# A change to a kernel

A Trainium2 kernel in raw Bass. Each change is traced through the code before it is run; then its result is given, and at the end why.

## The inputs

The reference program's inputs, by name, type and shape:

~~~text
L0_attn_x: float32 [8, 512, 128]
L0_attn_input_norm_w: float32 [128]
L0_attn_ffn_norm_w: float32 [128]
L0_attn_in_proj_W: float32 [128, 512]
L0_attn_conv_W: float32 [4, 1, 256]
L0_attn_conv_b: float32 [256]
L0_attn_dt_W: float32 [256, 256]
L0_attn_dt_b: float32 [256]
L0_attn_B_W: float32 [256, 64]
L0_attn_C_W: float32 [256, 64]
L0_attn_A_log: float32 [64]
L0_attn_out_proj_W: float32 [256, 128]
L0_attn_gate_W: float32 [128, 256]
L0_attn_up_W: float32 [128, 256]
L0_attn_down_W: float32 [256, 128]
L0_ffn_k0: bool [256, 512]
L0_ffn_k1: bool [512, 512]
L0_ffn_k2: bool [512, 128]
L0_ffn_s0: float32 []
L0_ffn_s1: float32 []
L0_ffn_s2: float32 []
~~~

## The kernel

This version passes the check below. Parts that the changes do not touch are left out, as marked.

~~~python
from contextlib import ExitStack
import concourse.bass as bass
from concourse import mybir
F32 = mybir.dt.float32
BF16 = mybir.dt.bfloat16
U8 = mybir.dt.uint8
ALU = mybir.AluOpType
ACT = mybir.ActivationFunctionType
P = 128
EPS = 1e-5
DT_MIN, DT_MAX = 0.001, 0.1
def mamba_and_binary_mlp_block(nc: bass.Bass, x, norm_w, ffn_w, in_w, conv_w, conv_b, dt_w, dt_b, b_w, c_w,
                               a_log, out_w, gate_w, up_w, down_w, k0, k1, k2, s0, s1, s2, out):
    B, T, D = x.shape
    E = in_w.shape[1] // 2
    N = a_log.shape[0]
    I = gate_w.shape[1]
    H1, H2 = k0.shape[1], k1.shape[1]
    EH = E // P
    IH = I // P
    NJ = T // P
# ... lines 22 to 27 stand in the diff
    TC = 16
    NC = T // TC
    HALF = B // 2
    HQ = Q // 2
    HROW = P // 2
    PROWS = NP * NP * 2
    UROWS = NP * NP * HALF
# ... lines 35 to 38 left out
    STEPS = 2 * TC
    LAG = 3
    TS = 2
    NDEC = 6
# ... lines 43 to 49 left out
    GT = TG // TC
    GTOK = GT * P
    u_stage = nc.dram_tensor("u_stage", (B, NP, T, E), BF16, kind="Internal").ap()
    dt_stage = nc.dram_tensor("dt_stage", (2, T // TS, Q, TS, E), F32, kind="Internal").ap()
    b_stage = nc.dram_tensor("b_stage", (B, NP, NP, T, 2 * N), BF16, kind="Internal").ap()
    with ExitStack() as ctx:
        def sb(name, shape, dt=F32):
            return ctx.enter_context(nc.sbuf_tensor(name, shape, dt))
        def sem(name):
# ... lines 59 to 65 stand in the diff
        w_up = sb("w_up", [P, I])
        w_down = sb("w_down", [P, IH, D])
        nw_col = sb("nw_col", [P, 1])
        fw_col = sb("fw_col", [P, 1])
        cb_col = sb("cb_col", [P, EH])
        a_col = sb("a_col", [P, 3])
        s_col = sb("s_col", [P, 3])
        s_fold = sb("s_fold", [P, 2])
        silu_z = sb("silu_z", [P, EH, B, T])
# ... lines 75 to 86 stand in the diff
        x_first_loaded = sem("x_first_loaded")
        x_rest_loaded = sem("x_rest_loaded")
        def settle(eng):
            eng.wait_ge(weights, NWEIGHTS)
        def wait_all(eng, waits):
            settle(eng)
            for s, v in waits:
# ... lines 94 to 151 stand in the diff
            stats = pb("stats", [P, 2, NJ, 6])
# ... lines 153 to 159 stand in the diff
            u_tok = pb("u_tok", [P, NJ, E])
            u_rest = pb("u_rest", [P, NJ, E])
            b_tok = pb("b_tok", [P, NJ, N])
            b_rest = pb("b_rest", [P, NJ, N])
            u_parts = pb("u_parts", [P, 2, NP, NJ, E], BF16)
            b_parts = pb("b_parts", [P, 2, NP, NJ, 2 * N], BF16)
            names = ("stats_ready moments_ready rms_ready normed_ready normed_t_ready n_feat_ready "
# ... lines 167 to 173 stand in the diff
                def run(q, bb):
                    def at(stage, d):
                        sq, sbb = q + (bb + d) // 2, (bb + d) % 2
# ... lines 177 to 202 stand in the diff
                        sp.dma_start(dt_stage[bb, :, q].rearrange("(p c) s e -> p c (s e)", s=TS, p=P),
                                     dt_tok[:, bb].rearrange("p (c s) e -> p c (s e)", s=TS)
                                     ).then_inc(S[f"dt_stored{bb}"], 16)
                        for parts, stage, i0, i1, ready in (
                                [(u_parts, u_stage[n], 0, 2, "u_mid_ready")]
                                + [(b_parts, b_stage[n, i], 0, NP, "b_split") for i in range(NP)]
                                + [(u_parts, u_stage[n], 2, 3, "u_split")]):
                            wait_all(sp, [(S[ready], n + 1)])
                            sp.dma_start(stage[i0:i1].rearrange("i (p j) e -> p i (j e)", j=NJ),
                                         parts[:, bb, i0:i1].rearrange("p i j e -> p i (j e)")
# ... lines 213 to 227 stand in the diff
                        after(pool, "normed_ready", n, back=1)
                        var = mean_var[:, bb, :, 1]
                        steps = [
                            lambda: nc.gpsimd.tensor_tensor(nrm[:, 0], var, eps_t[:], ALU.add),
                            lambda: nc.gpsimd.tensor_tensor(nrm[:, 1], nrm[:, 0], mhalf[:], ALU.pow),
                            lambda: nc.gpsimd.tensor_tensor(nrm[:, 2], var, nrm[:, 1], ALU.mult),
# ... lines 234 to 240 left out
                        nc.gpsimd.tensor_tensor(nrm[:, 5], nrm[:, 4], nrm[:, 1], ALU.mult).then_inc(S["rms_ready"], 1)
# ... lines 242 to 247 left out
                    def first_rest(q, bb):
# ... lines 249 to 251 left out
                        nc.gpsimd.tensor_tensor(u_rest[:], u_tok[:], u_parts[:, bb, 0], ALU.subtract
                                                ).then_inc(S["u_r1_ready"], 1)
                    def second_rest(q, bb):
                        n = q * 2 + bb
                        after(pool, "u_mid_ready", n)
                        nc.gpsimd.tensor_tensor(u_parts[:, bb, 2], u_rest[:], u_parts[:, bb, 1], ALU.subtract
                                                ).then_inc(S["u_split"], 1)
                    def slot(at):
                        at(norms, 1)
                        at(first_rest, -2)
# ... lines 262 to 298 stand in the diff
                        if isinstance(n, int) and n == 0:
                            pe.wait_ge(weights, NWEIGHTS)
                        after(pe, "xc_ready", n)
                        after(pe, "v_ready", n, back=1)
                        for j in range(NJ):
                            for h in range(EH):
# ... lines 305 to 308 left out
                    def bc_products(q, bb):
                        n = q * 2 + bb
                        after(pe, "u_ready", n, back=1)
                        if isinstance(n, int) and n == 0:
                            pe.wait_ge(S["cb_placed"], 1)
                        for h in range(EH):
# ... lines 315 to 321 stand in the diff
                                ps[:, BT, j * P:(j + 1) * P],
                                cb_feat[:, bb, bass.ds(q, 1), j:T:NJ].rearrange("n o t -> n (o t)"), ident[:])
                        m.then_inc(S["b_proj_ready"], 1)
                        for j in range(NJ):
                            for h in range(EH):
                                m = nc.tensor.transpose(
                                    ps[:, XCT + j // 2, (j % 2) * E + h * P:(j % 2) * E + (h + 1) * P],
                                    xc_feat[:, bb, h, j:T:NJ], ident[:])
                        m.then_inc(S["xc_t_ready"], 1)
                    def slot(at):
                        at(dt_products, -1)
                        at(transpose_normed, 0)
# ... lines 334 to 349 stand in the diff
                        n = q * 2 + bb
                        after(act, "xc_t_ready", n, back=2)
                        for h in range(EH):
                            act.wait_ge(S["xc_proj_ready"], n * EH + h + 1)
# ... lines 354 to 363 stand in the diff
                        nc.scalar.copy(cb_feat[:, bb, bass.ds(q, 1), :].rearrange("p o t -> p (o t)"),
                                       ps[:, CB, :]).then_inc(S["c_ready"], 1)
                    def dt_exp(q, bb):
                        n = q * 2 + bb
                        after(act, "v_ready", n)
                        nc.scalar.activation(soft[:, 0], soft[:, 0], ACT.Exp).then_inc(S["exp_ready"], 1)
                    def dt_log(q, bb):
# ... lines 371 to 378 stand in the diff
                                                        ("b", b_tok, b_parts, "b_copied")):
                            after(act, ready, n)
                            nc.scalar.copy(half(kind, parts, bb, 0), tok[:]).then_inc(S[kind + "_hi_ready"], 1)
                    def half(kind, parts, bb, i):
# ... lines 383 to 388 stand in the diff
                    def slot(at):
                        at(first_parts, -2)
                        at(normed_to_sbuf, 0)
                        at(c_to_sbuf, -1)
                        at(dt_exp, -1)
                        at(second_parts, -2)
# ... lines 395 to 408 stand in the diff
                        after(dve, "stats_ready", n)
                        nc.vector.memset(wait_mark[:], 0.0)
# ... lines 411 to 418 stand in the diff
                        after(dve, "normed_t_ready", n, back=2)
                        for j in range(NJ):
                            m = nc.vector.tensor_scalar(normed[:, bb, j], token_tile(n, j), mean_var[:, bb, j, 0:1],
                                                        nrm[:, 5, j:j + 1], ALU.subtract, ALU.mult)
                        m.then_inc(S["normed_ready"], 1)
                    def dt_bias(q, bb):
                        n = q * 2 + bb
                        after(dve, "tok_proj_ready", n)
                        if isinstance(n, int) and n == 0:
                            dve.wait_ge(weights, NWEIGHTS)
# ... lines 429 to 433 left out
                    def b_to_sbuf(q, bb):
# ... lines 435 to 437 left out
                        nc.vector.tensor_copy(b_tok[:], ps[:, BT, :].rearrange("p (j n) -> p j n", j=NJ)[:, :, 1 - bb:P:2]
                                              ).then_inc(S["b_copied"], 1)
                    def exp_to_p(q, bb):
# ... lines 441 to 443 left out
                        nc.vector.tensor_scalar(soft[:, 1], soft[:, 0], 1.0, None, ALU.min).then_inc(S["w1_step"], 1)
                        dve.wait_ge(S["w1_step"], n + 1)
# ... lines 446 to 465 left out
                    def first_rests(q, bb):
# ... lines 467 to 469 left out
                        nc.vector.tensor_tensor(b_rest[:], b_tok[:], b_parts[:, bb, 0, :, bb:P:2], ALU.subtract
                                                ).then_inc(S["b_r1_ready"], 1)
# ... lines 472 to 486 left out
                    def prepare_scan():
                        dve.wait_ge(const_done, 1)
# ... lines 489 to 510 stand in the diff
            a_ready = sem("a_ready")
            x_in = pb("x_in", [P, GT, D])
            y_tok = pb("y_tok", [P, GT, E])
# ... lines 514 to 522 left out
            base = pb("base", [P, GT, D])
# ... lines 524 to 534 left out
            G = {n: sem(n) for n in names.split()}
# ... lines 536 to 555 left out
            def after(eng, name, g, per=1, back=0):
                if isinstance(g, int) and g - back < 0:
                    return
                eng.wait_ge(G[name], (g - back + 1) * per)
            def columns(ap, part, steps):
                n = ap.shape[-1] // len(steps)
# ... lines 562 to 569 stand in the diff
            self_decayed = [sem(f"self_decayed{p}") for p in range(Q // 2)]
            acc_decayed = sem("acc_decayed")
            self_input = sem("self_input")
            acc_state = sem("acc_state")
            self_state = [sem(f"self_state{p}") for p in range(Q // 2)]
            acc_copied = sem("acc_copied")
            contracted = sem("contracted")
            y_kept = sem("y_kept")
            c_placed = sem("c_placed")
            SELFP, FA, ACCP, YP, FB = 0, 2, 3, 6, 7
# ... lines 580 to 598 left out
            def wait_step(eng, s, t):
                if known(t) and t < 0:
                    return
                eng.wait_ge(s, t + 1)
            with nc.Block() as block:
                @block.sync
                def _(sp):
                    def load_dt(c, slot, waits):
                        wait_all(sp, waits)
                        for bb in range(2):
                            sp.dma_start(decay[bb:P:2, slot].rearrange("n q t e -> n (q t e)"),
# ... lines 610 to 640 stand in the diff
                        for j in range(GT):
                            sp.dma_start(x_in[:, j, :], x[:, bass.ds(g * TG + j * TC, TC), :]
                                         ).then_inc(G["f_x_loaded"], 16)
                    def store(g):
                        wait_all(sp, [(G["f_result"], g + 1)])
# ... lines 646 to 648 left out
                    def body(i, m, last=False):
                        t0 = i * STEPS
                        def next_dt(*done):
                            for k in done:
                                if not (last and k // TS + NDEC - 1 >= BTS):
                                    load_dt(i * BTS + k // TS + NDEC - 1, (m * BTS + k // TS - 1) % NDEC,
# ... lines 655 to 665 stand in the diff
                        next_dt(*range(8, 13, TS))
# ... lines 667 to 677 stand in the diff
                    with sp.Fori(1, (BODIES - 1) // CYCLE) as r:
                        for m in range(CYCLE):
# ... lines 680 to 683 left out
                    sp.wait_ge(G["f_stored"], 16 * GT * NG)
                @block.gpsimd
                def _(pool):
                    def decay_self(i, k, m):
                        t = i * STEPS + k
                        if k % 2 == 0:
                            pool.wait_ge(decay_ready, i * (STEPS // 2) + k // 2 + 1)
                        if known(t) and t == 0:
                            pool.wait_ge(start_zeroed, 1)
                        for p in range(HQ):
                            wait_step(pool, self_state[p], t - 1)
                            nc.gpsimd.tensor_tensor(decayed[:, p], decay[:, dec_slot(m, k), p, k % TS, :],
                                                    state[:, (k - 1) % RING, p * E:(p + 1) * E], ALU.mult
                                                    ).then_inc(self_decayed[p], 1)
                    def finish(g, k):
                        if k == K_RSTD_SUM:
                            after(pool, "f_mv_ready", g)
                            after(pool, "f_xn_ready", g, back=1)
                            nc.gpsimd.tensor_tensor(f_nrm[:, 0], f_mv[:, :, 1], eps_t[:, 0:GT], ALU.add
                                                    ).then_inc(G["f_rstd_sum"], 1)
                        if k == K_RSTD:
                            after(pool, "f_rstd_sum", g)
                            nc.gpsimd.tensor_tensor(f_nrm[:, 1], f_nrm[:, 0], mhalf[:, 0:GT], ALU.pow
                                                    ).then_inc(G["f_rstd_ready"], 1)
                        if k == K_RRMS_SUM:
                            after(pool, "f_sumsq_ready", g)
                            after(pool, "f_n2_ready", g, back=1)
                            nc.gpsimd.tensor_tensor(f_nrm[:, 2], sumsq[:], inv_d[:, 0:GT], ALU.mult
                                                    ).then_inc(G["f_mean_square"], 1)
                            after(pool, "f_mean_square", g)
                            nc.gpsimd.tensor_tensor(f_nrm[:, 2], f_nrm[:, 2], eps_t[:, 0:GT], ALU.add
                                                    ).then_inc(G["f_rrms_sum"], 1)
                        if k == K_RRMS:
                            after(pool, "f_rrms_sum", g)
                            nc.gpsimd.tensor_tensor(f_nrm[:, 3], f_nrm[:, 2], mhalf[:, 0:GT], ALU.pow
                                                    ).then_inc(G["f_rrms_ready"], 1)
                        if k == K_BASE:
                            after(pool, "f_x1_ready", g)
                            after(pool, "f_result", g, back=1)
                            nc.gpsimd.tensor_tensor(base[:], x_in[:], x1[:], ALU.add).then_inc(G["f_base"], 1)
                    def step(i, k, m, r):
                        decay_self(i, k, m)
                        finish_groups(finish, i, k)
                    chunks(pool, step)
                    finish_last(finish)
                @block.tensor
# ... lines 730 to 736 stand in the diff
                        return slice(f * HROW, f * HROW + UROWS)
                    def acc_matmul(m, k, p):
                        cb, kk = (k // TC) % 2, k % TC
                        return nc.tensor.matmul(ps[:, acc_bank(m, k), p * E:(p + 1) * E],
                                                b_rows[rows(1), cb, p, kk, :], moving[rows(1), cb, kk, :],
                                                start=False, stop=False, skip_group_check=True)
                    def self_matmul(k, p):
                        cb, kk = (k // TC) % 2, k % TC
                        return nc.tensor.matmul(ps[:, SELFP + k % 2, p * E:(p + 1) * E], b_rows[rows(0), cb, p, kk, :],
                                                moving[rows(0), cb, kk, :], start=True, stop=True)
                    def wait_chunk(i, k):
                        cb, kk = (k // TC) % 2, k % TC
                        if kk == 0:
                            pe.wait_ge(chunk_loaded[cb], (i + k // STEPS + 1) * (16 * LOADS))
                            pe.wait_ge(b_loaded[cb], (i + k // STEPS + 1) * (16 * Q))
# ... lines 752 to 756 left out
                    def products(i, k, m):
# ... lines 758 to 763 left out
                        for p in range(HQ):
                            acc = acc_matmul(m, k, p)
                            if p == HQ - 1:
                                acc.then_inc(acc_state, 1)
# ... lines 768 to 771 left out
                    def contract(i, k):
# ... lines 773 to 775 left out
                        cb, kk = (k // TC) % 2, k % TC
# ... lines 777 to 886 left out
                def _(act):
                    act.wait_ge(weights, NWEIGHTS)
                    nc.scalar.activation(a_col[:, 1:2], a_col[:, 0:1], ACT.Exp).then_inc(a_exp, 1)
                    act.wait_ge(a_exp, 1)
                    nc.scalar.mul(a_col[:, 2:3], a_col[:, 1:2], -1.0).then_inc(a_ready, 1)
                    act.wait_ge(a_ready, 1)
                    def exp_decay(i, k, m, r):
# ... lines 894 to 899 left out
                        pair = decay[:, slot, :, ts:ts + 2, :].rearrange("p q t e -> p q (t e)")
                        nc.scalar.activation(pair, pair, ACT.Exp, scale=a_col[:, 2:3]).then_inc(decay_ready, 1)
# ... lines 902 to 907 left out
                    def copy_state(i, k, m):
# ... lines 909 to 911 left out
                        act.wait_ge(acc_state, t + 2)
# ... lines 913 to 961 left out
                def _(dve):
                    nc.vector.memset(state[:, RING - 1, 0:SELF], 0.0).then_inc(start_zeroed, 1)
                    def step(i, k, m, r):
                        t = i * STEPS + k
                        if k % 2 == 0:
                            dve.wait_ge(decay_ready, i * (STEPS // 2) + k // 2 + 1)
                        dve.wait_ge(acc_state, t + 1)
# ... lines 969 to 986 left out
                    def binary_weights(k):
                        if k == 10:
                            dve.wait_ge(weights, NWEIGHTS)
                            nc.vector.tensor_scalar(s_fold[:], s_col[:, 1:3], 2.0, None, ALU.mult).then_inc(bin_step, 1)
                        if k == 12:
                            dve.wait_ge(bin_loaded, 16 * 3)
                            nc.vector.tensor_tensor(w0[:], k0_raw[:, 0, :], k0_raw[:, 1, :], ALU.subtract).then_inc(bin_step, 1)
                        if k == 14:
                            nc.vector.tensor_scalar(w2[:], k2_raw[:], 2.0, -1.0, ALU.mult, ALU.add).then_inc(bin_step, 1)
                        if k == 16:
                            dve.wait_ge(bin_step, 3)
                            nc.vector.tensor_scalar(w0[:], w0[:], 2.0, None, ALU.mult).then_inc(bin_ready, 1)
                        if k == 18:
                            nc.vector.tensor_scalar(w2[:], w2[:], s_fold[:, 1:2], None, ALU.mult).then_inc(bin_ready, 1)
                        if k == 20:
                            nc.vector.tensor_scalar(w1[:], k1_raw[:], 2.0, -1.0, ALU.mult, ALU.add).then_inc(bin_ready, 1)
                    def keep_y(chunk, g, cb):
                        dve.wait_ge(contracted, (chunk + 1) * TC)
                        after(dve, "f_y_t_ready", g, back=1)
                        nc.vector.tensor_copy(y_tok[:, cb], ps[:, YP, 0:E]).then_inc(y_kept, 1)
                    def finish(g, k):
# ... lines 1008 to 1062 left out
                        if k == K_HID:
# ... lines 1064 to 1066 left out
                            nc.vector.scalar_tensor_tensor(gate[:].rearrange("p h t -> p (h t)"),
                                                           gate[:].rearrange("p h t -> p (h t)"), 0.5, ps[:, FA, :],
                                                           ALU.mult, ALU.mult).then_inc(G["f_hid_ready"], 1)
# ... lines 1070 to 1120 left out
~~~

## The check

Each version is built for the chip and then run in the instruction-level simulator with its race detector on. The run must end, and the outputs must be finite and agree with the reference within bounds. A version can fail by a data race, a semaphore race, a deadlock, NaN or inf, wrong values, a read of memory that it has not written, or a refusal by the build. The simulator fills memory that was never written with NaN and refuses most reads of bytes that still belong to an earlier tile.

## Change 1, to the kernel above

~~~diff
--- before.py
+++ after.py
@@ -22,6 +22,7 @@
     NP = 3
     Q = B // 2
     TAPS = conv_w.shape[0]
+    XB = B // 2
     PAD_L = (TAPS - 1) // 2
     TPAD = T + TAPS - 1
     assert D == P and 2 * N == P and T % P == 0
@@ -59,7 +60,7 @@
             return ctx.enter_context(nc.semaphore(name))
         ps = ctx.enter_context(nc.psum_tensor("ps", [P, 8, 512], F32))
         ident = sb("ident", [P, P])
-        zero_w = sb("zero_w", [P, P])
+        zero_b = sb("zero_b", [P, E], BF16)
         mhalf = sb("mhalf", [P, NJ])
         w_out = sb("w_out", [P, EH, D])
         w_gate = sb("w_gate", [P, I])
@@ -75,12 +76,22 @@
         cb_feat = sb("cb_feat", [P, 2, Q, T])
         b_rows = sb("b_rows", [P, 2, HQ, TC, P], BF16)
         c_cols = sb("c_cols", [P, 2, Q, TC * 2 * TC])
+        moving = sb("moving", [P, 2, TC, E], BF16)
+        k0_raw = sb("k0_raw", [P, 2, H1], U8)
+        k1_raw = sb("k1_raw", [P, H1 // P, H2], U8)
+        k2_raw = sb("k2_raw", [P, H2 // P, D], U8)
         wait_mark = sb("wait_mark", [P, 1])
+        table_mark = sb("table_mark", [P, 1])
         inv_d = sb("inv_d", [P, NJ])
         eps_t = sb("eps_t", [P, NJ])
         parity = sb("parity", [P, 2])
         first_weights = sem("first_weights")
         weights = sem("weights")
+        bin_loaded = sem("bin_loaded")
+        chunk_loaded = [sem("chunk_loaded0"), sem("chunk_loaded1")]
+        b_loaded = [sem("b_loaded0"), sem("b_loaded1")]
+        rows_zeroed = sem("rows_zeroed")
+        const_set = sem("const_set")
         const_zero = sem("const_zero")
         const_done = sem("const_done")
         taps_ready = sem("taps_ready")
@@ -94,58 +105,50 @@
                 if not (isinstance(v, int) and v <= 0):
                     eng.wait_ge(s, v)
         c1 = ctx.enter_context(ExitStack())
-        x_tok = c1.enter_context(nc.sbuf_tensor("x_tok", [P, B, NJ, D], F32))
+        x_tok = c1.enter_context(nc.sbuf_tensor("x_tok", [P, XB, NJ, D], F32))
         w_in = c1.enter_context(nc.sbuf_tensor("w_in", [P, 2 * E], F32))
         w_tap = c1.enter_context(nc.sbuf_tensor("w_tap", [P, TAPS, E], F32))
         w_dt = c1.enter_context(nc.sbuf_tensor("w_dt", [P, EH, E], F32))
         cb_raw = c1.enter_context(nc.sbuf_tensor("cb_raw", [P, EH, 2, N], F32))
         w_cb = c1.enter_context(nc.sbuf_tensor("w_cb", [P, EH, 2, P], F32))
         dtb_bc = c1.enter_context(nc.sbuf_tensor("dtb_bc", [P, E], F32))
-        with ExitStack() as c0:
-            conv_bc = c0.enter_context(nc.sbuf_tensor("conv_bc", [P, TAPS, E], F32))
-            with nc.Block() as block:
-                first_loads = [
-                    (w_in[:], in_w),
-                    (conv_bc[:], conv_w.rearrange("k o e -> o k e").partition_broadcast(P).rearrange("p o k e -> p (o k) e")),
-                    (nw_col[:], norm_w.unsqueeze(1)),
-                ] + [(cb_col[:, h:h + 1], conv_b[h * P:(h + 1) * P].unsqueeze(1)) for h in range(EH)]
-                loads = [
-                    (w_dt[:], dt_w.rearrange("(h p) e -> p h e", p=P)),
-                    (cb_raw[:, :, 0], c_w.rearrange("(h p) n -> p h n", p=P)),
-                    (cb_raw[:, :, 1], b_w.rearrange("(h p) n -> p h n", p=P)),
-                    (dtb_bc[:], dt_b.partition_broadcast(P)),
-                    (w_out[:], out_w.rearrange("(h p) d -> p h d", p=P)),
-                    (w_gate[:], gate_w), (w_up[:], up_w), (w_down[:], down_w.rearrange("(h p) d -> p h d", p=P)),
-                    (fw_col[:], ffn_w.unsqueeze(1)),
-                    (a_col[0:P:2, 0:1], a_log.unsqueeze(1)), (a_col[1:P:2, 0:1], a_log.unsqueeze(1)),
-                    (s_col[:, 0:1], s0.partition_broadcast(P)), (s_col[:, 1:2], s1.partition_broadcast(P)),
-                    (s_col[:, 2:3], s2.partition_broadcast(P)),
-                ]
-                NFIRST = 16 * len(first_loads)
-                NWEIGHTS = 16 * len(loads)
-                tokens_in = x.rearrange("b (p j) d -> p b (j d)", j=NJ)
-                x_rows = x_tok[:].rearrange("p b j d -> p b (j d)")
-                @block.sync
-                def _(sp):
-                    sp.dma_start(x_rows[:, 0:2], tokens_in[:, 0:2]).then_inc(x_first_loaded, 16)
-                    for dst, src in first_loads:
-                        sp.dma_start(dst, src, allow_slow_non_contiguous=True).then_inc(first_weights, 16)
-                @block.gpsimd
-                def _(pool):
-                    nc.gpsimd.memset(ident[:], 0.0).then_inc(const_zero, 1)
-                    nc.gpsimd.memset(zero_w[:], 0.0)
-                    nc.gpsimd.memset(mhalf[:], -0.5)
-                    nc.gpsimd.memset(eps_t[:], EPS)
-                    nc.gpsimd.memset(inv_d[:], 1.0 / D)
-                    pool.wait_ge(const_zero, 1)
-                    nc.gpsimd.affine_select(out=ident[:], in_=ident[:], compare_op=ALU.not_equal, fill=1.0, base=0,
-                                            pattern=[[-1, P]], channel_multiplier=1).then_inc(const_done, 1)
-                @block.vector
-                def _(dve):
-                    dve.wait_ge(first_weights, NFIRST)
-                    for k in range(TAPS):
-                        tap = nc.vector.tensor_tensor(w_tap[:, k, :], w_in[:, 0:E], conv_bc[:, k, :], ALU.mult)
-                    tap.then_inc(taps_ready, 1)
+        conv_bc = c1.enter_context(nc.sbuf_tensor("conv_bc", [P, TAPS, E], F32))
+        first_loads = [
+            (w_in[:], in_w),
+            (conv_bc[:], conv_w.rearrange("k o e -> o k e").partition_broadcast(P).rearrange("p o k e -> p (o k) e")),
+            (nw_col[:], norm_w.unsqueeze(1)),
+        ] + [(cb_col[:, h:h + 1], conv_b[h * P:(h + 1) * P].unsqueeze(1)) for h in range(EH)]
+        loads = [
+            (w_dt[:], dt_w.rearrange("(h p) e -> p h e", p=P)),
+            (cb_raw[:, :, 0], c_w.rearrange("(h p) n -> p h n", p=P)),
+            (cb_raw[:, :, 1], b_w.rearrange("(h p) n -> p h n", p=P)),
+            (dtb_bc[:], dt_b.partition_broadcast(P)),
+            (w_out[:], out_w.rearrange("(h p) d -> p h d", p=P)),
+            (w_gate[:], gate_w), (w_up[:], up_w), (w_down[:], down_w.rearrange("(h p) d -> p h d", p=P)),
+            (fw_col[:], ffn_w.unsqueeze(1)),
+            (a_col[0:P:2, 0:1], a_log.unsqueeze(1)), (a_col[1:P:2, 0:1], a_log.unsqueeze(1)),
+            (s_col[:, 0:1], s0.partition_broadcast(P)), (s_col[:, 1:2], s1.partition_broadcast(P)),
+            (s_col[:, 2:3], s2.partition_broadcast(P)),
+        ]
+        NFIRST = 16 * len(first_loads)
+        NWEIGHTS = 16 * len(loads)
+        tokens_in = x.rearrange("b (p j) d -> p b (j d)", j=NJ)
+        x_rows = x_tok[:].rearrange("p b j d -> p b (j d)")
+        def load_u(sp, t, cb):
+            for f in range(2):
+                r0 = f * HROW
+                sp.dma_start(moving[r0:r0 + UROWS, cb].rearrange("r t e -> r (t e)"),
+                             u_stage[f * HALF:(f + 1) * HALF, :, bass.ds(t, TC), :]
+                             .rearrange("b i t e -> (b i) (t e)")
+                             .unsqueeze(1).broadcast_to([HALF * NP, NP, TC * E])
+                             ).then_inc(chunk_loaded[cb], 16)
+        def load_b(sp, t, cb, pairs):
+            for pair in pairs:
+                r0 = (pair // HQ) * HROW + (pair % HQ) * PROWS
+                sp.dma_start(b_rows[r0:r0 + PROWS, cb, pair % HQ].rearrange("r t n -> r (t n)"),
+                             b_stage[2 * pair:2 * pair + 2, :, :, bass.ds(t, TC), :]
+                             .rearrange("b i j t n -> (b i j) (t n)")
+                             ).then_inc(b_loaded[cb], 16)
         with c1:
             def pb(name, shape, dt=F32):
                 return c1.enter_context(nc.sbuf_tensor(name, shape, dt))
@@ -153,7 +156,7 @@
             mean_var = pb("mean_var", [P, 2, NJ, 2])
             nrm = pb("nrm", [P, 6, NJ])
             normed = pb("normed", [P, 2, NJ, D])
-            n_feat = pb("n_feat", [P, 2, TPAD])
+            n_feat = pb("n_feat", [P, B, TPAD])
             xc_feat = pb("xc_feat", [P, 2, EH, T])
             soft = pb("soft", [P, 3, NJ, E])
             dt_tok = pb("dt_tok", [P, 2, NJ, E])
@@ -167,7 +170,7 @@
                      "xc_proj_ready z_proj_ready xc_ready z_ready tok_proj_ready xc_t_ready b_proj_ready c_proj_ready c_ready "
                      "v_ready exp_ready p_ready ln_ready log_err_ready dt0_ready dt_ready u_ready "
                      "b_copied u_split b_split parts_stored0 parts_stored1 dt_stored0 dt_stored1 pads_ready nrm_step "
-                     "cb_placed u_hi_ready b_hi_ready u_r1_ready b_r1_ready u_mid_ready b_mid_ready w1_step")
+                     "b_zeroed cb_placed u_hi_ready b_hi_ready u_r1_ready b_r1_ready u_mid_ready b_mid_ready w1_step")
             S = {n: sem(n) for n in names.split()}
             STORES = 2 + NP
             def batches(eng, slot, filling=None):
@@ -177,26 +180,27 @@
                         if not isinstance(q, int) or 0 <= sq * 2 + sbb < B:
                             stage(sq, sbb)
                     slot(at)
-                for s in range(-1, 4):
+                for s in range(-1, B + 2):
                     run(s // 2, s % 2)
                     if s == 0 and filling is not None:
                         filling()
-                with eng.Fori(2, Q - 1) as q:
-                    for bb in range(2):
-                        run(q, bb)
-                for s in range(B - 2, B + 2):
-                    run(s // 2, s % 2)
             def after(eng, name, n, per=1, back=0):
                 if isinstance(n, int) and n - back < 0:
                     return
                 eng.wait_ge(S[name], (n - back + 1) * per)
             NRM, BT, XC, DTT, CB, XCT = 0, 1, 2, 4, 6, 6
+            ZB = (XC, NRM)
             with nc.Block() as block:
                 @block.sync
                 def _(sp):
+                    sp.dma_start(x_rows[:, 0:2], tokens_in[:, 0:2]).then_inc(x_first_loaded, 16)
+                    for dst, src in first_loads:
+                        sp.dma_start(dst, src, allow_slow_non_contiguous=True).then_inc(first_weights, 16)
                     for dst, src in loads:
                         sp.dma_start(dst, src, allow_slow_non_contiguous=True).then_inc(weights, 16)
-                    sp.dma_start(x_rows[:, 2:B], tokens_in[:, 2:B]).then_inc(x_rest_loaded, 16)
+                    sp.dma_start(x_rows[:, 2:XB], tokens_in[:, 2:XB]).then_inc(x_rest_loaded, 16)
+                    for dst, src in ((k0_raw, k0), (k1_raw, k1), (k2_raw, k2)):
+                        sp.dma_start(dst[:], src.rearrange("(h p) f -> p h f", p=P)).then_inc(bin_loaded, 16)
                     def store(q, bb):
                         n = q * 2 + bb
                         wait_all(sp, [(S["dt_ready"], n + 1)])
@@ -213,15 +217,33 @@
                                          ).then_inc(S[f"parts_stored{bb}"], 16)
                     for q in range(Q):
                         for bb in range(2):
+                            n = q * 2 + bb
+                            if n < B - XB and n % 2 == 0:
+                                sp.wait_ge(S["normed_ready"], n + 2)
+                                sp.dma_start(x_rows[:, n:n + 2], tokens_in[:, XB + n:XB + n + 2]
+                                             ).then_inc(x_rest_loaded, 16)
                             store(q, bb)
+                    sp.wait_ge(rows_zeroed, 2)
                     for bb in range(2):
                         sp.wait_ge(S[f"parts_stored{bb}"], Q * (16 * STORES))
+                    for cb in range(2):
+                        load_u(sp, cb * TC, cb)
+                        load_b(sp, cb * TC, cb, range(Q))
+                    for bb in range(2):
                         sp.wait_ge(S[f"dt_stored{bb}"], Q * 16)
                 @block.gpsimd
                 def _(pool):
+                    nc.gpsimd.memset(ident[:], 0.0).then_inc(const_zero, 1)
+                    nc.gpsimd.memset(mhalf[:], -0.5)
+                    nc.gpsimd.memset(inv_d[:], 1.0 / D)
+                    nc.gpsimd.memset(eps_t[:], EPS).then_inc(const_set, 1)
+                    pool.wait_ge(const_zero, 1)
+                    nc.gpsimd.affine_select(out=ident[:], in_=ident[:], compare_op=ALU.not_equal, fill=1.0, base=0,
+                                            pattern=[[-1, P]], channel_multiplier=1).then_inc(const_done, 1)
+                    nc.gpsimd.memset(zero_b[:], 0.0)
                     nc.gpsimd.memset(n_feat[:, :, 0:PAD_L], 0.0)
-                    nc.gpsimd.memset(n_feat[:, :, PAD_L + T:TPAD], 0.0)
-                    nc.gpsimd.memset(b_parts[:], 0.0).then_inc(S["pads_ready"], 1)
+                    nc.gpsimd.memset(n_feat[:, :, PAD_L + T:TPAD], 0.0).then_inc(S["pads_ready"], 1)
+                    pool.wait_ge(const_set, 1)
                     def norms(q, bb):
                         n = q * 2 + bb
                         after(pool, "moments_ready", n)
@@ -262,37 +284,46 @@
                         at(log_err, -1)
                         at(second_rest, -2)
                     def prepare_scan():
+                        nc.gpsimd.memset(b_parts[:], 0.0).then_inc(S["b_zeroed"], 1)
                         pool.wait_ge(weights, NWEIGHTS)
                         for bb in range(2):
                             for kind in range(2):
                                 m = nc.gpsimd.tensor_copy(w_cb[:, :, bb, (bb + kind) % 2:P:2], cb_raw[:, :, kind])
                         m.then_inc(S["cb_placed"], 1)
-                        nc.gpsimd.memset(b_rows[:, 0], 0.0)
+                        nc.gpsimd.memset(b_rows[:, 0], 0.0).then_inc(rows_zeroed, 1)
                     batches(pool, slot, prepare_scan)
                 @block.tensor
                 def _(pe):
                     pe.wait_ge(const_done, 1)
-                    pe.wait_ge(taps_ready, 1)
                     def transpose_normed(q, bb):
                         n = q * 2 + bb
                         after(pe, "normed_ready", n)
-                        after(pe, "z_ready", n, back=1)
+                        after(pe, "n_feat_ready", n, back=1)
                         for j in range(NJ):
                             m = nc.tensor.transpose(ps[:, NRM, j * P:(j + 1) * P], normed[:, bb, j], ident[:])
                         m.then_inc(S["normed_t_ready"], 1)
                     def project(q, bb):
                         n = q * 2 + bb
+                        if isinstance(n, int) and n == 0:
+                            pe.wait_ge(taps_ready, 1)
                         after(pe, "n_feat_ready", n)
                         after(pe, "xc_ready", n, back=1)
                         for h in range(EH):
                             for k in range(TAPS):
                                 m = nc.tensor.matmul(ps[:, XC + h, :], w_tap[:, k, h * P:(h + 1) * P],
-                                                     n_feat[:, bb, k:k + T], start=(k == 0), stop=(k == TAPS - 1))
+                                                     n_feat[:, bass.ds(n, 1), k:k + T].rearrange("d o t -> d (o t)"),
+                                                     start=(k == 0), stop=(k == TAPS - 1))
                             m.then_inc(S["xc_proj_ready"], 1)
-                        after(pe, "b_copied", n, back=1)
+                    def project_z(n):
+                        if n == 0:
+                            pe.wait_ge(S["xc_ready"], B)
+                        if n == 1:
+                            pe.wait_ge(S["b_copied"], B)
+                        if n >= 2:
+                            pe.wait_ge(S["z_ready"], n - 1)
                         for h in range(EH):
-                            m = nc.tensor.matmul(ps[:, NRM + h, :], w_in[:, E + h * P:E + (h + 1) * P],
-                                                 n_feat[:, bb, PAD_L:PAD_L + T], start=True, stop=True)
+                            m = nc.tensor.matmul(ps[:, ZB[n % 2] + h, :], w_in[:, E + h * P:E + (h + 1) * P],
+                                                 n_feat[:, n, PAD_L:PAD_L + T], start=True, stop=True)
                         m.then_inc(S["z_proj_ready"], 1)
                     def dt_products(q, bb):
                         n = q * 2 + bb
@@ -315,7 +346,7 @@
                             m = nc.tensor.matmul(ps[:, CB, :], w_cb[:, h, bb, :], xc_feat[:, bb, h, :],
                                                  start=(h == 0), stop=(h == EH - 1))
                         m.then_inc(S["c_proj_ready"], 1)
-                        after(pe, "z_ready", n)
+                        after(pe, "b_copied", n, back=1)
                         after(pe, "c_ready", n)
                         for j in range(NJ):
                             m = nc.tensor.transpose(
@@ -334,16 +365,19 @@
                         at(bc_products, -1)
                         at(project, 0)
                     batches(pe, slot)
+                    for n in range(B):
+                        project_z(n)
                 @block.scalar
                 def _(act):
+                    act.wait_ge(const_set, 1)
+                    nc.scalar.activation(table_mark[:], eps_t[:, 0:1], ACT.Silu)
                     act.wait_ge(first_weights, NFIRST)
                     act.wait_ge(S["pads_ready"], 1)
                     def normed_to_sbuf(q, bb):
                         n = q * 2 + bb
                         after(act, "normed_t_ready", n)
-                        after(act, "z_proj_ready", n, back=2)
                         nc.scalar.activation(
-                            n_feat[:, bb, PAD_L:PAD_L + T].rearrange("d (p j) -> d p j", j=NJ),
+                            n_feat[:, bass.ds(n, 1), PAD_L:PAD_L + T].rearrange("d o (p j) -> d (o p) j", j=NJ),
                             ps[:, NRM, :].rearrange("d (j p) -> d p j", j=NJ), ACT.Copy, scale=nw_col[:, 0:1]
                         ).then_inc(S["n_feat_ready"], 1)
                     def silus(q, bb):
@@ -354,10 +388,10 @@
                             m = nc.scalar.activation(xc_feat[:, bb, h, :], ps[:, XC + h, :], ACT.Silu,
                                                      bias=cb_col[:, h:h + 1])
                         m.then_inc(S["xc_ready"], 1)
-                        after(act, "z_proj_ready", n)
-                        m = nc.scalar.activation(silu_z[:, :, bass.ds(n, 1), :].rearrange("p h o t -> p h (o t)"),
-                                                 ps[:, NRM:NRM + EH, :], ACT.Silu)
-                        m.then_inc(S["z_ready"], 1)
+                    def silu_of_z(n):
+                        act.wait_ge(S["z_proj_ready"], n + 1)
+                        nc.scalar.activation(silu_z[:, :, n, :], ps[:, ZB[n % 2]:ZB[n % 2] + EH, :], ACT.Silu
+                                             ).then_inc(S["z_ready"], 1)
                     def c_to_sbuf(q, bb):
                         n = q * 2 + bb
                         after(act, "c_proj_ready", n)
@@ -371,8 +405,13 @@
                         n = q * 2 + bb
                         after(act, "p_ready", n)
                         nc.scalar.activation(soft[:, 0], soft[:, 1], ACT.Ln, bias=1.0).then_inc(S["ln_ready"], 1)
+                        if isinstance(n, int) and n == B - 1:
+                            for z in range(2):
+                                silu_of_z(z)
                     def first_parts(q, bb):
                         n = q * 2 + bb
+                        if isinstance(n, int) and n == 0:
+                            act.wait_ge(S["b_zeroed"], 1)
                         if not (isinstance(q, int) and q == 0):
                             act.wait_ge(S[f"parts_stored{bb}"], q * (16 * STORES))
                         for kind, tok, parts, ready in (("u", u_tok, u_parts, "u_ready"),
@@ -383,6 +422,8 @@
                         return parts[:, bb, i, :, bb:P:2] if kind == "b" else parts[:, bb, i]
                     def second_parts(q, bb):
                         n = q * 2 + bb
+                        if isinstance(n, int) and n == B - 1:
+                            silu_of_z(2)
                         for kind, rest, parts in (("u", u_rest, u_parts), ("b", b_rest, b_parts)):
                             after(act, kind + "_r1_ready", n)
                             nc.scalar.copy(half(kind, parts, bb, 1), rest[:]).then_inc(S[kind + "_mid_ready"], 1)
@@ -395,14 +436,16 @@
                         at(dt_log, -1)
                         at(silus, 0)
                     batches(act, slot)
+                    for z in range(3, B):
+                        silu_of_z(z)
                 @block.vector
                 def _(dve):
                     def moments(q, bb):
                         n = q * 2 + bb
-                        if not isinstance(n, int) or n < 2:
+                        if n < 2:
                             dve.wait_ge(x_first_loaded, 16)
-                        if not isinstance(n, int) or n >= 2:
-                            dve.wait_ge(x_rest_loaded, 16)
+                        else:
+                            dve.wait_ge(x_rest_loaded, n // 2 * 16)
                         for j in range(NJ):
                             m = nc.vector.bn_stats(stats[:, bb, j], token_tile(n, j))
                         m.then_inc(S["stats_ready"], 1)
@@ -411,8 +454,13 @@
                         for j in range(NJ):
                             m = nc.vector.bn_aggr(mean_var[:, bb, j], stats[:, bb, j])
                         m.then_inc(S["moments_ready"], 1)
+                        if isinstance(n, int) and n == 0:
+                            dve.wait_ge(first_weights, NFIRST)
+                            for k in range(TAPS):
+                                tap = nc.vector.tensor_tensor(w_tap[:, k, :], w_in[:, 0:E], conv_bc[:, k, :], ALU.mult)
+                            tap.then_inc(taps_ready, 1)
                     def token_tile(n, j):
-                        return x_tok[:, bass.ds(n, 1), j].rearrange("p o d -> p (o d)")
+                        return x_tok[:, n % XB, j]
                     def normalize(q, bb):
                         n = q * 2 + bb
                         after(dve, "rms_ready", n)
@@ -489,22 +537,17 @@
                         for bb in range(2):
                             nc.vector.tensor_reduce(parity[:, bb:bb + 1], ident[:, bb:P:2], mybir.AxisListType.X, ALU.add)
                         nc.vector.memset(c_cols[:], 0.0)
-                        nc.vector.memset(b_rows[:, 1], 0.0)
+                        nc.vector.memset(b_rows[:, 1], 0.0).then_inc(rows_zeroed, 1)
                     batches(dve, slot, prepare_scan)
         with ExitStack() as c2:
             def pb(name, shape, dt=F32):
                 return c2.enter_context(nc.sbuf_tensor(name, shape, dt))
-            moving = pb("moving", [P, 2, TC, E], BF16)
             decay = pb("decay", [P, NDEC, Q, TS, E])
             state = pb("state", [P, RING, QE])
             decayed = pb("decayed", [P, Q // 2, E])
-            k0_raw = pb("k0_raw", [P, 2, H1], U8)
-            k1_raw = pb("k1_raw", [P, H1 // P, H2], U8)
-            k2_raw = pb("k2_raw", [P, H2 // P, D], U8)
             w0 = pb("w0", [P, H1])
             w1 = pb("w1", [P, H1 // P, H2])
             w2 = pb("w2", [P, H2 // P, D])
-            bin_loaded = sem("bin_loaded")
             bin_step = sem("bin_step")
             bin_ready = sem("bin_ready")
             a_exp = sem("a_exp")
@@ -562,8 +605,6 @@
                 return ap[:, part * n:(part + 1) * n]
             def share(items, part, parts):
                 return items[part * len(items) // parts:(part + 1) * len(items) // parts]
-            chunk_loaded = [sem("chunk_loaded0"), sem("chunk_loaded1")]
-            b_loaded = [sem("b_loaded0"), sem("b_loaded1")]
             start_zeroed = sem("start_zeroed")
             dt_loaded = [sem(f"dt_loaded{j}") for j in range(NDEC)]
             decay_ready = sem("decay_ready")
@@ -610,31 +651,8 @@
                                          dt_stage[bb, bass.ds(c, 1)].rearrange("c q t e -> c (q t e)")
                                          .broadcast_to([N, Q * TS * E])
                                          ).then_inc(dt_loaded[slot], 16)
-                    def load_u(t, cb, waits):
-                        wait_all(sp, waits)
-                        for f in range(2):
-                            r0 = f * HROW
-                            sp.dma_start(moving[r0:r0 + UROWS, cb].rearrange("r t e -> r (t e)"),
-                                         u_stage[f * HALF:(f + 1) * HALF, :, bass.ds(t, TC), :]
-                                         .rearrange("b i t e -> (b i) (t e)")
-                                         .unsqueeze(1).broadcast_to([HALF * NP, NP, TC * E])
-                                         ).then_inc(chunk_loaded[cb], 16)
-                    def load_b(t, cb, pairs):
-                        for pair in pairs:
-                            r0 = (pair // HQ) * HROW + (pair % HQ) * PROWS
-                            sp.dma_start(b_rows[r0:r0 + PROWS, cb, pair % HQ].rearrange("r t n -> r (t n)"),
-                                         b_stage[2 * pair:2 * pair + 2, :, :, bass.ds(t, TC), :]
-                                         .rearrange("b i j t n -> (b i j) (t n)")
-                                         ).then_inc(b_loaded[cb], 16)
-                    load_dt(0, 0, [])
-                    load_u(0, 0, [])
-                    load_b(0, 0, range(Q))
-                    for c in range(1, NDEC):
+                    for c in range(NDEC):
                         load_dt(c, c, [])
-                    load_u(TC, 1, [])
-                    load_b(TC, 1, range(Q))
-                    for dst, src in ((k0_raw, k0), (k1_raw, k1), (k2_raw, k2)):
-                        sp.dma_start(dst[:], src.rearrange("(h p) f -> p h f", p=P)).then_inc(bin_loaded, 16)
                     def load_tokens(g):
                         if not (known(g) and g == 0):
                             wait_all(sp, [(G["f_base"], g)])
@@ -655,11 +673,12 @@
                                             [(self_state[1], t0 + k)])
                         first = known(i) and i == 0
                         if not first:
-                            load_u(t0 + TC, 1, [(acc_state, t0 + 1)])
-                            load_b(t0 + TC, 1, range(0, 2))
+                            wait_all(sp, [(acc_state, t0 + 1)])
+                            load_u(sp, t0 + TC, 1)
+                            load_b(sp, t0 + TC, 1, range(0, 2))
                         next_dt(*range(TS, 5, TS))
                         if not first:
-                            load_b(t0 + TC, 1, range(2, Q))
+                            load_b(sp, t0 + TC, 1, range(2, Q))
                         next_dt(*([6] if TS == 2 else []))
                         if not (known(i) and i < 2):
                             store(i - 2)
@@ -667,11 +686,12 @@
                         load_tokens(i)
                         next_dt(*range(12 + TS, 17, TS))
                         if not last:
-                            load_u(t0 + STEPS, 0, [(acc_state, t0 + TC + 1)])
-                            load_b(t0 + STEPS, 0, range(0, 2))
+                            wait_all(sp, [(acc_state, t0 + TC + 1)])
+                            load_u(sp, t0 + STEPS, 0)
+                            load_b(sp, t0 + STEPS, 0, range(0, 2))
                         next_dt(*range(16 + TS, 21, TS))
                         if not last:
-                            load_b(t0 + STEPS, 0, range(2, Q))
+                            load_b(sp, t0 + STEPS, 0, range(2, Q))
                         next_dt(*range(20 + TS, STEPS + 1, TS))
                     for i in range(3):
                         body(i, i)
@@ -730,7 +750,7 @@
                 def _(pe):
                     for f in range(NACC):
                         for h in range(2):
-                            m = nc.tensor.matmul(ps[:, ACCP + f, h * E:(h + 1) * E], zero_w[:, :], w_gate[:, 0:E],
+                            m = nc.tensor.matmul(ps[:, ACCP + f, h * E:(h + 1) * E], zero_b[:, 0:P], zero_b[:, 0:E],
                                                  start=(h == 0), stop=(h == 1), skip_group_check=True)
                     m.then_inc(acc_state, 1)
                     def rows(f):
~~~

### Trace

1. The diff in order, without judgement.
   - `XB = B // 2` is added. `zero_w` becomes `zero_b` (bf16).
   - `moving`, `k0_raw`, `k1_raw`, `k2_raw`, `bin_loaded`, `chunk_loaded` and `b_loaded` move to the outer scope. `table_mark`, `rows_zeroed` and `const_set` are new.
   - `x_tok` shrinks to XB batches. `conv_bc` lives through all of phase 1, and the first Block is merged into the second. `load_u` and `load_b` become shared.
   - `n_feat` grows to B slots; `b_zeroed` is added; `Fori` becomes a full unroll.
   - SP: first loads, binary loads, x reloads into slots 0:2 and 2:4, and the first u and b chunks.
   - Pool: constants, with the `b_parts` memset moved to `prepare_scan`.
   - PE: z products move to a tail, on banks `ZB = (XC, NRM)`. ACT: `silu_of_z`. DVE: taps inside `moments(0)`.
   - Phase 2: initial u, b and binary loads dropped; the zeroing matmul reads `zero_b`.

2. Sizes. `ps[:, XC + h, :]` takes T columns, so T=512 and NJ=4. Two E-wide blocks fill a bank in `XCT`, so E=256 and EH=2. `UROWS = 9*HALF` must fit 64 rows, and B=8 gives 36; Q=4, HQ=2, XB=4.

3. Does the unroll keep the trips? Before: s=-1..3, then q=2 (s=4,5), then s=6..9. After: `range(-1, B + 2)` is -1..9. The trips are identical, and n is now always an int, so `if n < 2` is legal.

4. Space in phase 1, bytes per partition, taking TAPS=4, I=256 and H1=H2=512.
   - Outer: ident 512, zero_b 512, four weights 4096, silu_z 32768, cb_feat 16384, b_rows 16384, c_cols 16384, moving 16384, raw bytes 3584, small ones about 112: 107120.
   - Phase weights: x_tok 8192, w_in 2048, w_tap 4096, w_dt 2048, cb_raw 1024, w_cb 2048, dtb_bc 1024, conv_bc 4096: 24576.
   - Work: stats, mean_var and nrm 352, normed 4096, n_feat 8*515*4=16480, xc_feat 8192, soft 12288, dt_tok 8192, u_tok and u_rest 8192, b_tok and b_rest 2048, u_parts 12288, b_parts 6144: 78272.
   - Sum 209968. The Trainium skill's SBUF page gives about 208 KiB usable, 212992. It fits by about 3 KiB. The tap count and H sizes are those of the inputs, but this is close. Phase 2 only has buffers moved between scopes and gains almost nothing.

5. Constants, with the old Block barrier gone. Pool now runs `pool.wait_ge(const_set, 1)` before `norms`. The increment sits on the `eps_t` memset, after `mhalf` and `inv_d`. The skill's GPSIMD page says each core starts N+1 after its own share of N, so completion of the last memset covers the earlier two. ACT waits `const_set` before reading `eps_t[:, 0:1]`, and nothing reads `table_mark`. PE waits `const_done`. `zero_b` is read only in the next Block.

6. Taps. DVE waits `first_weights` for all of NFIRST, then writes `w_tap`; PE waits `taps_ready` in `project(0)`. `w_in` for `project_z` is covered by the same chain. ACT waits `first_weights` itself for `nw_col` and `cb_col`. Can `moments(0)` block? It waits only on SP loads issued first, so no cycle forms.

7. `n_feat`. The dropped wait `z_proj_ready, back=2` guarded slot reuse; with `bass.ds(n, 1)` over 8 slots there is no reuse. The pads of all slots are set before `pads_ready`, which ACT waits on before any `n_feat_ready`, so `project` reads written pads.

8. `b_parts`. The memset now follows Pool slot 0. Its first other writer is `first_parts(0)` at s=2, which waits `b_zeroed`. DVE and `store` follow through `b_hi_ready` and `b_split`. Pool slot 0 needs only `moments(1)`, so the memset is reached.

9. PSUM in the steady part. Bank 0: `transpose_normed(n)` waits `n_feat_ready` for n-1, the only reader. Bank 1 now holds only BT: `bc_products(n)` waits `b_copied, back=1`, whose reader is DVE's copy. Banks 2 and 3 keep `xc_ready, back=1`. The removed z waits guarded z data that is no longer there.

10. PSUM in the tail.
    - z0 goes to banks 2,3 after `xc_ready >= 8`, so `silus(7)` has read them.
    - z1 goes to banks 0,1 after `b_copied >= 8`; bank 0's last reader was awaited through `n_feat_ready` in `project(7)`.
    - For n>=2, `z_ready >= n-1` means silu n-2 on the same banks is done: n=2 waits 1, n=7 waits 6.
    - Writer and reader always stand on different bank pairs.

11. Can the tail deadlock? At s=8 ACT does `c_to_sbuf(7)`, `dt_exp(7)`, `second_parts(6)`, Ln for 7, then silu 0 and 1. z1 needs `b_copied` 8, which needs `bc_products(7)`, which needs `c_ready(7)`, already issued. Reuse of `b_tok` needs the batch 6 copies, also earlier on ACT. The Ln increment precedes the silu wait, so DVE's `dt_and_u` is not held. At s=9, silu 2 needs z2, which needs `z_ready >= 1`, already met. The last trip, silu 7, needs z7, which needs silu 5. No cycle shows.

12. x reloads. SP at n=0 waits `normed_ready >= 2`, so both readers of slots 0:2 are done, then loads batches 4,5. At n=2 it waits 4 and loads 6,7 into 2:4. `n % XB` maps 4..7 to 0..3. DVE waits 16, 32, 48. Does SP block itself? `store(1)` needs slot 3, whose `moments(4)` needs the reload issued at n=0; `store(3)` needs slot 5, whose `moments(6)` needs the one issued at n=2 before `store(2)`. Both are in flight in time.

13. Can two loads be counted on `x_rest_loaded` at once? The skill's DMA page warns that two in-flight DMAs sharing a semaphore can meet a wait early. reload is issued after `normalize(1)` and the first wait is in `moments(2)`; whether both fall in DVE slot 1 the left-out list must say. If `moments(2)` comes before `normalize(1)`, the wait of 16 is met before the second DMA is issued; if not, the two may overlap. DVE's slot list is left out, so this stays open. Pool's own list begins with `at(norms, 1)`, which suggests the leading stage comes first.

14. Early chunk loads. SP waits `rows_zeroed >= 2` (Pool for `b_rows[:, 0]`, DVE for `[:, 1]`) and both `parts_stored` totals, Q*80, before reading `u_stage` and `b_stage`. All destinations are outer buffers, so transfers still in flight at the phase end hit no freed memory. PE waits the same chunk counts as before. Later reloads keep their `acc_state` waits through `wait_all`. `bin_loaded` still reaches 48 before DVE reads.

15. Zeroing matmul: both operands bf16, [128,128] and [128,256], fp32 into half a bank, `start` on h=0 only. The h=1 matmul finds clear bits and overwrites with 0. This is legal, and the former use of `w_gate` is gone.

16. Weighing. No printed line fails. The riskiest accesses are the reloads of `x_tok`, closed against readers by `sp.wait_ge(S["normed_ready"], n + 2)`; what remains is the shared count of step 13 and the narrow space of step 4. The forecast is a pass.

Verdict before the run: it passes the check (chance of passing: 74 in 100).

### Result

The version failed with a semaphore race.

~~~text
SemaphoreRace: SP (I-77) increments semaphore 113:x_rest_loaded from 16 to 32 and is not ordered after DVE (I-1052)'s wait for it >= 16, which can be met by SP (I-72) (incremented it to 16) and also by this update: on hardware the wait may pass after either.
~~~

## Trying a fix

Step 13 left this open. SP's update of `x_rest_loaded` from 16 to 32 is the n=0 reload, unordered against the DVE wait for 16, so `normalize(1)` likely precedes `moments(2)`. The n=2 reload repeats the slip, 32 to 48. Each must await the previous load.

~~~diff
--- before.py
+++ after.py
@@ -221,4 +221,5 @@
                             if n < B - XB and n % 2 == 0:
                                 sp.wait_ge(S["normed_ready"], n + 2)
+                                sp.wait_ge(x_rest_loaded, (n // 2 + 1) * 16)
                                 sp.dma_start(x_rows[:, n:n + 2], tokens_in[:, XB + n:XB + n + 2]
                                              ).then_inc(x_rest_loaded, 16)
~~~

SP waits for 16 before the n=0 reload and for 32 before the n=2 one, so each uncounted increment follows those that DVE's wait counts. Both awaited loads are already issued on SP and need nothing later, so no cycle arises. No space or semaphore is added. What remains is a second fault hidden behind the first, chiefly in the z tail, the early chunk loads or the phase change. Chance of passing: 82 in 100.

The patched version passed the check.

The run confirms that the added wait removes the race, in the simulator and not on a chip. It cures the fault, which lay in the n=0 reload alone. "The n=2 reload repeats the slip" was wrong. That reload is issued after `store(1)`, which waits for the `u_split` of `second_rest(1)`. In Pool's slot 3 `second_rest(1)` comes after `norms(4)`, which waits for `moments(4)`, and there DVE has already waited for 32. At n=2 the added wait only repeats an order that held without it. "Each must await the previous load" is too strong, since a semaphore per load would also do. DVE's list is left out, but the message settles the order that the try called likely: had `moments(2)` come before `normalize(1)`, the wait on `normed_ready` would have put the increment after DVE's wait for 16. The n=0 reload can no longer overlap the load before it, and stores queued behind the wait may be held back.

## Why change 1 failed

The rule: for a wait for at least a count, an increment that it did not count is safe if ordered after the wait, or after the increments it counted. It races only when ordered after neither.

In the original kernel one DMA incremented this semaphore, so no later increment existed. The change added two. The first, of the n=0 reload, was held by `normed_ready` alone, which there says that old tokens were read, not that the previous load has landed.

On a chip the ambiguity can matter: the Trainium skill's DMA page says that two DMAs in flight on one semaphore can fill a count between them before the earlier one has landed. `moments(2)` could then read rows of `x_tok` that had not arrived.

The trace in hindsight. Step 13 raised the right question on `x_rest_loaded` and named both orders, then leaned on Pool's `at(norms, 1)` for DVE's order. Pool's list says nothing of where DVE puts `normalize` against `moments`, and whether "both fall in DVE slot 1" rests on left-out lines too. The message shows that `normalize(1)` precedes `moments(2)`, so the order it guessed for these two was wrong. It tested only the first reload; the second is safe by the order that step 12 rightly saw, that `store(1)` needs slot 3 and with it `moments(4)`.

With the order unknown, the safe question was whether any printed line orders the reload after the first load. `sp.wait_ge(S["normed_ready"], n + 2)` does not do so by itself; the patched version adds a wait that does. Step 16 wrote "No printed line fails" with that question open, and 74 was too high for it.

Step 8's "Pool slot 0 needs only `moments(1)`" is too narrow: in `norms(1)` the line `after(pool, "normed_ready", n, back=1)` waits for `normalize(0)` as well. Step 6's "It waits only on SP loads issued first" likewise leaves out the wait of `moments(0)` on its own `stats_ready`. Neither makes a cycle or plays a part in the failure.

To carry over. When a change adds further DMA increments to one semaphore, check at every intermediate wait that the next increment is ordered after that wait or after the increments it counts; a wait that only frees the buffer for reuse need not order either.
